# A change to a kernel

A Trainium2 kernel in raw Bass. Each change is traced through the code before it is run; then its result is given, and at the end why.

## The inputs

From the reference program:

~~~python
kernel_name = 'mk_conv_preact_d2_conv_nchw32_f63137'
_drawn_inputs = setup_inputs
def setup_inputs(seed: int = 0):
    np.random.seed(seed)
    _w = jnp.asarray
    def _rec_inputs():
        import jax
        import jax.numpy as jnp
        _gk = jax.random.key(seed)
        x = 7.22e-05 + 1 * jax.random.normal(jax.random.fold_in(_gk, 1), (4, 32, 256, 256), jnp.float32)
        return x
    x = _rec_inputs()
    def _L0_conv_setup():
        import jax, jax.numpy as jnp
        import numpy as np
        PI = np.pi
        EPS_A = 0.0001
        def _frft_1d(x, a):
            a = jnp.clip(a, EPS_A, 2.0 - EPS_A)
            N = x.shape[-1]
            x = jnp.fft.ifftshift(x, axes=-1)
            alpha = a * PI / 2.0
            tan_a2 = jnp.tan(a * PI / 4.0)
            sin_a = jnp.sin(alpha)
            n = jnp.arange(N, dtype=jnp.float32) - N // 2
            c1 = jnp.exp(-1j * PI * n ** 2 * tan_a2 / N)
            c2 = jnp.exp(-1j * PI * n ** 2 / (N * sin_a))
            y = jnp.fft.ifft(jnp.fft.fft(x * c1, axis=-1) * c2, axis=-1)
            y = y * c1 / jnp.sqrt(jnp.abs(sin_a) + 1e-12)
            return jnp.fft.fftshift(y, axes=-1)
        def _frft2d(x, ax, ay):
            y = _frft_1d(x, ay)
            y = jnp.swapaxes(_frft_1d(jnp.swapaxes(y, -1, -2), ax), -1, -2)
            return y
        key = jax.random.key(seed)
        kx, = jax.random.split(key, 1)
        B, C, H, W = (4, 32, 256, 256)
        x = jax.random.normal(kx, (B, C, H, W), dtype=jnp.float32)
        alpha = jnp.float32(0.5)
        w = jnp.zeros((C, 2 * C), dtype=jnp.float32)
        w = w.at[jnp.arange(C), jnp.arange(C)].set(1.0)
        return {'x': x, 'alpha': alpha, 'w': w}
    _L0_conv_all = _L0_conv_setup()
    _L0_conv_in = {k: v for k, v in _L0_conv_all.items() if k in ('alpha', 'w', )}
    del _L0_conv_all
    def _L1_conv_setup():
        import jax, jax.numpy as jnp
        import numpy as np
        key = jax.random.key(seed)
        k1, k2 = jax.random.split(key)
        x = jax.random.normal(k1, (8, 32, 252, 252), dtype=jnp.float32)
        weight = jax.random.normal(k2, (32, 32, 5, 5), dtype=jnp.float32)
        return {'x': x, 'weight': weight}
    _L1_conv_all = _L1_conv_setup()
    _L1_conv_in = {k: v for k, v in _L1_conv_all.items() if k in ('weight', )}
    del _L1_conv_all
    return {
        "x": x,
        "L0_conv_alpha": _L0_conv_in["alpha"],
        "L0_conv_w": _L0_conv_in["w"],
        "L1_conv_weight": _L1_conv_in["weight"],
    }
def setup_inputs(seed=0):
    import zlib
    import numpy as np
    out = dict(_drawn_inputs(seed))
    spreads = {}
    factors = {}
    for name, (base, spread) in spreads.items():
        noise = np.random.default_rng([zlib.crc32(name.encode()), seed]).standard_normal(out[name].shape)
        drawn = base * np.exp(spread * noise) if base else spread * noise
        out[name] = jnp.asarray(drawn.astype(out[name].dtype))
    for name, factor in factors.items():
        out[name] = (out[name] * factor).astype(out[name].dtype)
    return out
~~~

## The kernel

This version passes the check below. Parts that the changes do not touch are left out, as marked.

~~~python
from contextlib import ExitStack
import numpy as np
import concourse.bass as bass
from concourse import mybir
P = 128
F32 = mybir.dt.float32
F16 = mybir.dt.float16
I32 = mybir.dt.int32
ALU = mybir.AluOpType
ACT = mybir.ActivationFunctionType
AX_X = mybir.AxisListType.X
PI = float(np.float32(np.pi))
PI_LOW = float(np.pi - np.float64(np.float32(np.pi)))
HALF_PI = float(np.float32(np.pi / 2))
HALF_PI_LOW = float(np.pi / 2 - np.float64(np.float32(np.pi / 2)))
TWO_PI_A = 6.28125
TWO_PI_B = float(np.float32(2 * np.pi - TWO_PI_A))
TWO_PI_C = float(np.float32(2 * np.pi - TWO_PI_A - np.float64(np.float32(2 * np.pi - TWO_PI_A))))
ROUND = 12582912.0
X_SCALE = 64.0
G_SCALE = 4096.0
ROW_SCALE = 64.0
W_SCALE = 128.0
EPS = 1e-5
def frft_conv_kernel(nc, x, alpha, grid_sq, dft_cos, dft_sin, mix_w, conv_w, tap, quad_mean, out, pol_dram, x1_dram):
    B, C, H, W = x.shape
    Q = P // C
    NB = H // P
    EW, OW = W // 2 + 1, W // 2 - 1
    NBLK = H // Q
    WP = W + 4
    KT = 5
    CB = 5
    NCH = B * C
# ... lines 35 to 39 left out
    RAWS = 6
# ... lines 41 to 48 left out
    with ExitStack() as ctx:
        def sb(name, shape, dt=F32):
            return ctx.enter_context(nc.sbuf_tensor(name, shape, dt))
        psum = ctx.enter_context(nc.psum_tensor("psum", [P, 8, 512], F32))
# ... lines 53 to 55 left out
        dft = arena[:, 0:1024].rearrange("p (s k m) -> p s k m", s=2, k=2)
        kern = arena[:, 1024:3072].rearrange("p (s k n) -> p s k n", s=2, k=2)
        part_tmp = arena[:, 3072:6144].rearrange("p (i n) -> p i n", n=256)
        parts = arena[:, 6144:7680].rearrange("p (j n) -> p j n", j=3)
        g_sum = arena[:, 7680:8192]
        grid = arena[:, 8192:8712].rearrange("p (i n) -> p i n", i=2)
# ... lines 62 to 66 left out
        Grow = sb("Grow", [P, 2, NB, 2, H], F16)
        Gcol = sb("Gcol", [P, 2, 3 * (EW + OW)], F16)
        Gmid = sb("Gmid", [P, 2 * EW], F16)
        Gfull = sb("Gfull", [P, 2, NB, 3, H], F16)
        mid = sb("mid", [1, 2, 3, EW], F16)
# ... lines 72 to 76 left out
        mixw = sb("mixw", [P, 2, P])
        convw = sb("convw", [P, 2, 2, 3, KT, P], F16)
        convw_raw = sb("convw_raw", [P, 3, KT, P])
        tapm = sb("tapm", [P, 2, P])
        quadm = sb("quadm", [P, P])
        ones = sb("ones", [P, P])
        tiny = sb("tiny", [P, 1])
        x1t = sb("x1t", [P, 2, CB + 1, WP])
        conv_in = sb("conv_in", [P, 2, 2, CB + 1, WP], F16)
        outs = sb("outs", [P, 2, 2, W])
        ang_s = sb("ang_s", [P, 3, 3])
        sc = sb("sc", [P, 16])
        bst1 = sb("bst1", [P, 8, 6])
        mv1 = sb("mv1", [P, 2, 2])
        gw1 = sb("gw1", [P, 4, 2])
        gn1 = sb("gn1", [P, 2, 4])
# ... lines 93 to 99 stand in the diff
            gn2_v gn2_p gn2_read gn2_a gn2_done link2 w_ready
            xc_in0 xc_in1 xc_n xc_pad xc_extra xc_dif xc_hi xc_lo cv_mm cv_part cv_free cv_out0 cv_out1""".split()
        names += [f"{n}{i}" for n in ("pol_in", "res_in", "x1_out") for i in range(SLOTS)] + [f"raw_in{i}" for i in range(RAWS)]
        S = {n: ctx.enter_context(nc.semaphore(n)) for n in names}
# ... lines 104 to 106 left out
        def channel(m):
            return 0 <= m < NCH
# ... lines 109 to 112 left out
        def group_at(n, first):
            s, r = divmod(n - first, 4)
            return s if r == 0 and 0 <= s < NGROUP else None
# ... lines 116 to 140 left out
        def gcol_part(j):
            base, first, n = GCOL[j]
            part = parts[:, j, :].rearrange("p (i n) -> p i n", i=2)[:, :, first:first + n]
            return (part, *(Gcol[:, t, base + n:base + 3 * n].rearrange("p (i n) -> p i n", i=2) for t in range(2)))
        g_rows = [full.rearrange("p (i n) -> p i n", i=2) for full in (g_sum, parts[:, 2, :])]
        def minus_im(j):
            base, _, n = GCOL[j]
            return [Gcol[:, t, base:base + n] for t in range(2)]
        block = ctx.enter_context(nc.Block())
        @block.sync
# ... lines 151 to 162 stand in the diff
                else:
# ... lines 164 to 179 stand in the diff
                    sp.wait_ge(S[f"pol_out{k}"], loads(b * C + C - 4 + k, 4))
                wait(sp, "mix_mm", u - SLOTS + 1)
                sp.dma_start(polin[:, s].rearrange("p j t w -> p (j t w)"), pol_units[b, :, 4 * W * r:4 * W * (r + 1)])\
                    .then_inc(S[f"pol_in{s}"], 16)
                if u >= SLOTS:
                    sp.wait_ge(S[f"x1_out{s}"], stored(u - SLOTS))
                    sp.wait_ge(S["st2_done"], u - SLOTS + 1)
                sp.dma_start(res[:, s].rearrange("p j w -> p (j w)"), x_units[b, :, 2 * W * r:2 * W * (r + 1)])\
                    .then_inc(S[f"res_in{s}"], 16)
            def store_x1(u):
                b, r, s = u // NU, u % NU, u % SLOTS
                sp.wait_ge(S["x1_done"], u + 1)
# ... lines 192 to 195 left out
                for q, k, j, of in copies(r):
                    sp.dma_start(x1_blocks[b, :, q, k, :], res[of::Q, s, j, :]).then_inc(S[f"x1_out{s}"], 16)
            def store_pol(m):
                sp.wait_ge(S["ang_done"], m + 1)
                sp.dma_start(pol_rows[m], pol[:, m % 4].rearrange("p h t w -> p h (t w)")).then_inc(S[f"pol_out{m % 4}"], 16)
            def load_mid(m):
                sp.wait_ge(S["z_lo"], m + 1)
                wait(sp, "s2_mm", m - 1)
                for gt in range(2):
                    sp.dma_start(Zmid[4 * gt:4 * gt + 4, m % 2, :], Z[0:1, m % 2, 1].rearrange("p t i r -> p (t i r)")).then_inc(S[f"zmid_in{m % 2}"], 16)
            def load_chunk(k):
                cb, e = divmod(k, NCHUNK)
                if e == 0:
                    for s in range(SLOTS):
                        sp.wait_ge(S[f"x1_out{s}"], stored(max(u for u in range((cb + 1) * NU) if u % SLOTS == s)))
                wait(sp, "xc_lo", k - 1)
                sp.dma_start(x1t[:, k % 2, 0:CB, 1:1 + W], x1_dram[cb, :, 4 * e:4 * e + CB, :]).then_inc(S[f"xc_in{k % 2}"], 16)
            def store_out(k):
                cb, e = divmod(k, NCHUNK)
                for h in range(2):
                    sp.wait_ge(S["cv_free"], 2 * k + h + 1)
                    for j in range(2):
                        r = 16 * e + 8 * j + 4 * h
                        sp.dma_start(out[cb, :, r:r + Q, :], outs[:, h, j, :]).then_inc(S[f"cv_out{h}"], 16)
# ... lines 220 to 226 stand in the diff
                    load_chunk(chunk_at(n, 4))
                for u in units_at(n + 2):
                    load_unit(u)
                if channel(n) and not wide(n):
                    load_mid(n)
                if channel(n - 4):
# ... lines 233 to 237 left out
                if n % 2 and 2 * RAWS <= n + 13 < NCH:
                    load_raw((n + 13) // 2)
                if stat2_at(n, -8):
                    load_weights(stat2_at(n, -8))
            for h in range(2):
                sp.wait_ge(S[f"cv_out{h}"], 32 * B * NCHUNK)
        @block.gpsimd
        def _(pool):
# ... lines 246 to 255 stand in the diff
                    part, hi, lo = gcol_part(j)
                    ins = G.tensor_tensor(lo, part, hi, ALU.subtract)
                ins.then_inc(S["gcol_lo"], 1)
            def channel_lo(m):
                p, c = divmod(m, 2)
                pool.wait_ge(S["raw_hi"], m + 1)
                if wide(m):
                    G.tensor_tensor(split[:, p % 2, 1, :, c], row_halves(m), split[:, p % 2, 0, :, c], ALU.subtract)\
# ... lines 264 to 267 left out
                G.tensor_tensor(lo, f, hi, ALU.subtract).then_inc(S["raw_lo"], 1)
# ... lines 269 to 273 left out
            def chunk_differences(k):
                buf = x1t[:, k % 2]
                pool.wait_ge(S["xc_pad"], k + 1)
                G.tensor_tensor(buf[:, 5, :], buf[:, 2, :], buf[:, 3, :], ALU.subtract).then_inc(S["xc_extra"], 1)
                G.tensor_tensor(buf[:, 0, :], buf[:, 0, :], buf[:, 1, :], ALU.subtract)
                pool.wait_ge(S["xc_extra"], k + 1)
                G.tensor_tensor(buf[:, 2:5:2, :], buf[:, 2:5:2, :], buf[:, 1:4:2, :], ALU.subtract).then_inc(S["xc_dif"], 1)
            def chunk_lo(k):
                pool.wait_ge(S["xc_hi"], k + 1)
                G.tensor_tensor(conv_in[:, k % 2, 1], x1t[:, k % 2], conv_in[:, k % 2, 0], ALU.subtract).then_inc(S["xc_lo"], 1)
            def sum_of_squares(m):
                pool.wait_ge(S["sq_done"], m + 1)
                G.tensor_tensor(sq[:, m % 2, 0], sq[:, m % 2, 0], sq[:, m % 2, 1], ALU.add).then_inc(S["sum_done"], 1)
            def quotient(m):
                d = sq[:, m % 2, 0]
                pool.wait_ge(S["rec_done"], m + 1)
                G.tensor_tensor(sq[:, m % 2, 1], rec[:, m % 2:m % 2 + 1, :].to_broadcast([P, 2, W]), d[:, ::-1, :], ALU.mult)\
                    .then_inc(S["q_done"], 1)
                pool.wait_ge(S["q_done"], m + 1)
                G.tensor_tensor(pol[:, m % 4, :, 1, :], trf[:, m % 4, :, 0, :], sq[:, m % 2, 1], ALU.mult).then_inc(S["u_done"], 1)
            def denominator(m):
                pool.wait_ge(S["r_done"], m + 1)
                G.tensor_tensor(sq[:, m % 2, 0], sq[:, m % 2, 1], pol[:, m % 4, :, 0, :], ALU.add).then_inc(S["d_done"], 1)
# ... lines 297 to 302 stand in the diff
                    sum_of_squares(n - 2)
                if chunk_at(n, 2) is not None:
                    chunk_differences(chunk_at(n, 2))
                if chunk_at(n, 1) is not None:
                    chunk_lo(chunk_at(n, 1))
                if channel(n - 3):
                    quotient(n - 3)
                if channel(n - 2):
                    denominator(n - 2)
                if channel(n + 2):
                    channel_lo(n + 2)
                if n % 2 and channel(n + 3):
                    normalise_pair((n + 3) // 2)
        @block.scalar
        def _(act):
            A = nc.scalar
            act.wait_ge(S["setup_v"], 1)
# ... lines 320 to 333 stand in the diff
                    ins = A.copy(hi, part)
                ins.then_inc(S["gcol_hi"], 1)
            def folded_table_minus():
                act.wait_ge(S["gcol_lo"], 1)
                for j in range(2):
                    _, hi, lo = gcol_part(j)
                    for im, to in zip((hi[:, 1, :], lo[:, 1, :]), minus_im(j)):
                        ins = A.activation(to, im, ACT.Copy, scale=-1.0)
                ins.then_inc(S["gcol_ready"], 1)
            def root_of_variance1(s):
                act.wait_ge(S["st1_v"], 3 * s + 3)
                A.activation(gw1[:, 1, :], gw1[:, 0, :], ACT.Sqrt).then_inc(S["st1_a"], 1)
            def root_of_variance2(b):
                g = gn2[:, b % 2]
                act.wait_ge(S["gn2_v"], 4 * b + 3)
                A.activation(g[:, 5:6], g[:, 4:5], ACT.Sqrt).then_inc(S["gn2_a"], 1)
            def channel_hi(m):
                p, c = divmod(m, 2)
                wait(act, "s1_mm", 2 * p - 2)
                if wide(m):
                    act.wait_ge(S["norm_done"], p + 1)
                    A.copy(split[:, p % 2, 0, :, c], row_halves(m)).then_inc(S["raw_hi"], 1)
# ... lines 356 to 364 left out
            def odd_part(m):
# ... lines 366 to 368 left out
                A.copy(trf[:, m % 4, :, :, 0:EW:EW - 1], psum[:, 2:4, 0:2 * EW]
                       .rearrange("p j (i w) -> p j i w", i=2)[:, :, :, 0:EW:EW - 1]).then_inc(S["odd_done"], 1)
# ... lines 371 to 376 left out
            def root(m):
# ... lines 378 to 380 left out
                A.activation(sq[:, m % 2, 1], trf[:, m % 4, :, 1, :], ACT.Abs).then_inc(S["r_done"], 1)
            def angle(m):
                act.wait_ge(S["u_done"], m + 1)
                A.activation(pol[:, m % 4, :, 1, :], pol[:, m % 4, :, 1, :], ACT.Arctan)
                A.activation(trf[:, m % 4, :, 1, :], trf[:, m % 4, :, 1, :], ACT.Sign).then_inc(S["sgn_done"], 1)
            def normalise_x1(k):
# ... lines 387 to 389 left out
                A.activation(x1t[:, k % 2, 0:CB, 1:1 + W], x1t[:, k % 2, 0:CB, 1:1 + W], ACT.Identity,
                             bias=gn2[:, b % 2, 12:13], scale=gn2[:, b % 2, 11:12]).then_inc(S["xc_n"], 1)
            def chunk_hi(k):
                act.wait_ge(S["xc_dif"], k + 1)
                wait(act, "cv_mm", 3 * k - 3)
                A.copy(conv_in[:, k % 2, 0], x1t[:, k % 2]).then_inc(S["xc_hi"], 1)
            def rows_out(k, h):
                b = k // NCHUNK
                act.wait_ge(S["cv_mm"], 3 * k + 2 * h + 1)
                wait(act, f"cv_out{h}", 32 * k)
# ... lines 400 to 405 stand in the diff
                    folded_table_minus()
                if group_at(n, -3) is not None:
                    root_of_variance1(group_at(n, -3))
                if stat2_at(n, 3) is not None:
                    root_of_variance2(stat2_at(n, 3))
                if channel(n - 2):
                    squares(n - 2)
                if chunk_at(n, -2) is not None:
                    rows_out(chunk_at(n, -2), 1)
                if channel(n - 4):
                    angle(n - 4)
                if channel(n):
                    rows_hi(n)
                if channel(n - 2):
# ... lines 420 to 426 left out
                if chunk_at(n, -1) is not None:
                    rows_out(chunk_at(n, -1), 0)
                if chunk_at(n, 3) is not None:
                    normalise_x1(chunk_at(n, 3))
        @block.vector
        def _(dve):
            V = nc.vector
            chain = [0]
            def link(ins):
# ... lines 436 to 535 stand in the diff
            def channel_stats(m):
                p, c = divmod(m, 2)
                dve.wait_ge(S[f"raw_in{p % RAWS}"], loads(p, RAWS))
                V.bn_stats(bst1[:, m % 8, :], raw[:, p % RAWS, c].rearrange("p k w -> p (k w)")).then_inc(S["st1_bn"], 1)
            mean, var, root1, work1 = gw1[:, 2, :], gw1[:, 0, :], gw1[:, 1, :], gw1[:, 3, :]
            def spread1(s):
                dve.wait_ge(S["st1_bn"], 4 * s + 4)
                for g in range(2):
                    k = 4 * (s % 2) + 2 * g
                    ins = V.bn_aggr(mv1[:, g, :], bst1[:, k:k + 2, :].rearrange("p c s -> p (c s)"))
                ins.then_inc(S["st1_v"], 1)
            def mean1(s):
                dve.wait_ge(S["st1_p"], 2 * s + 1)
                V.tensor_copy(mean, sums1[:, 0:4:2])
                V.tensor_copy(var, sums1[:, 1:4:2]).then_inc(S["st1_read"], 1)
                dve.wait_ge(S["st1_read"], s + 1)
                link1(V.tensor_tensor(work1, mv1[:, :, 0], mean, ALU.subtract), s, 1)
                V.tensor_tensor(work1, work1, work1, ALU.mult).then_inc(S["st1_v"], 1)
            def var1(s):
                dve.wait_ge(S["st1_p"], 2 * s + 2)
                ins = V.scalar_tensor_tensor(var, sums1_sq, EPS, var, ALU.add, ALU.add)
                ins.then_inc(S["st1_v"], 1)
            def scale1(s):
                k = 2 * (s % 2)
                dve.wait_ge(S["st1_a"], s + 1)
                link1(V.reciprocal(work1, root1), s, 2)
                link1(V.tensor_tensor(work1, work1, var, ALU.mult), s, 3)
                link1(V.tensor_tensor(work1, work1, root1, ALU.add), s, 4)
                link1(V.tensor_scalar(work1, work1, 0.5, None, ALU.mult), s, 5)
# ... lines 565 to 570 stand in the diff
                    wait(dve, "raw_lo", 2 * (p - 2) + 2)
                dve.wait_ge(S["norm_done"], p + 1)
                a = raw[:, s].rearrange("p c k w -> p (c k) w")
                e = fold[:, k].rearrange("p f c k w -> p f (c k) w")
                V.tensor_copy(e[:, :, :, 0].rearrange("p f n -> p n f"), a[:, :, 0:P + 1:P])
                V.tensor_tensor(e[:, 0, :, 1:P], a[:, :, 1:P], a[:, :, W - 1:P:-1], ALU.add)
                V.tensor_tensor(e[:, 1, :, 1:P], a[:, :, 1:P], a[:, :, W - 1:P:-1], ALU.subtract).then_inc(S["fold_done"], 1)
            def rows_lo(m):
                dve.wait_ge(S["z_hi"], m + 1)
                V.tensor_tensor(Z[:, m % 2, :, 1].rearrange("p f i r -> p f (i r)"), psum[:, 0:2, :],
                                Z[:, m % 2, :, 0].rearrange("p f i r -> p f (i r)"), ALU.subtract).then_inc(S["z_lo"], 1)
            def full_rows(m):
                dve.wait_ge(S["s2_mm"], m + 1)
                wait(dve, "ang_done", m - 3)
                V.tensor_copy(trf[:, m % 4].rearrange("p j i w -> p j (i w)"), psum[:, 2:4, :]).then_inc(S["y_free"], 1)
            def butterflies(m):
# ... lines 587 to 590 left out
                V.tensor_tensor(trf[:, m % 4, :, :, W - 1:EW - 1:-1], ev, od, ALU.subtract).then_inc(S["y_free"], 1)
            def reciprocal(m):
                dve.wait_ge(S["p_done"], m + 1)
                V.reciprocal(rec[:, m % 2], rec[:, m % 2]).then_inc(S["rec_done"], 1)
            def sum_of_squares(m):
                dve.wait_ge(S["sq_done"], m + 1)
                V.tensor_tensor(sq[:, m % 2, 0], sq[:, m % 2, 0], sq[:, m % 2, 1], ALU.add).then_inc(S["sum_done"], 1)
            def signed_angle(m):
                dve.wait_ge(S["sgn_done"], m + 1)
                V.scalar_tensor_tensor(pol[:, m % 4, :, 1, :], pol[:, m % 4, :, 1, :], float(np.pi / 4), trf[:, m % 4, :, 1, :],
                                       ALU.subtract, ALU.mult).then_inc(S["ang_done"], 1)
# ... lines 602 to 609 left out
            def pad_x1(k):
# ... lines 611 to 613 left out
                V.tensor_copy(buf[:, 0:CB, W + 1:W + 3], buf[:, 0:CB, W - 1:W - 3:-1]).then_inc(S["xc_pad"], 1)
            def add_middle(k):
                b = k // NCHUNK
                dve.wait_ge(S["cv_mm"], 3 * k + 2)
                for h in range(2):
                    dve.wait_ge(S["cv_part"], 2 * k + h + 1)
                    V.scalar_tensor_tensor(outs[:, h], psum[:, 6, :].rearrange("p (j w) -> p j w", j=2), gn2[:, b % 2, 9:10],
                                           outs[:, h], ALU.mult, ALU.add).then_inc(S["cv_free"], 1)
# ... lines 622 to 640 left out
            def scale2(b):
# ... lines 642 to 647 left out
                V.tensor_tensor(wmax[:, 1:2], wmax[:, 0:1], g[:, 10:11], ALU.add).then_inc(S["gn2_v"], 1)
# ... lines 649 to 651 left out
                dve.wait_ge(S["w_in"], 16 * (b + 1))
                V.scalar_tensor_tensor(convw_raw[:, 0:2, 3, :], tapm[:, :, :], g[:, 10:11], convw_raw[:, 0:2, 3, :],
                                       ALU.mult, ALU.add).then_inc(S["link2"], 1)
# ... lines 655 to 665 left out
            def weights(b):
                g, to = gn2[:, b % 2], convw[:, b % 2]
                wait(dve, "cv_mm", 3 * NCHUNK * (b - 1))
                V.tensor_scalar(to[:, 0], convw_raw[:, :, :, :], g[:, 14:15], None, ALU.mult).then_inc(S["w_ready"], 1)
                dve.wait_ge(S["w_ready"], 2 * b + 1)
                V.scalar_tensor_tensor(to[:, 1], convw_raw[:, :, :, :], g[:, 14:15], to[:, 0], ALU.mult, ALU.subtract)\
                    .then_inc(S["w_ready"], 1)
                V.tensor_copy(g[:, 15:16], g[:, 14:15]).then_inc(S["link2"], 1)
            for n in range(FIRST, LAST + 2):
# ... lines 675 to 683 stand in the diff
                if stat2_at(n, 1) is not None:
                    mean2(stat2_at(n, 1))
                if stat2_at(n, 2) is not None:
                    var2(stat2_at(n, 2))
                if channel(n - 3):
                    reciprocal(n - 3)
                if stat2_at(n, 3) is not None:
# ... lines 691 to 693 left out
                if channel(n - 2) and wide(n - 2):
                    sum_of_squares(n - 2)
                if channel(n):
                    rows_lo(n)
                if channel(n - 4):
                    signed_angle(n - 4)
                if units:
# ... lines 701 to 716 stand in the diff
        @block.tensor
        def _(pe):
            T = nc.tensor
            pe.wait_ge(S["g_ready"], 1)
            for j, r, tables in ((0, 0, (0,)), (1, 0, (1,)), (2, 1, (0, 1))):
                terms = [(t, k) for t in tables for k in range(2)]
                for t, k in terms:
                    ins = T.matmul(psum[:, j, :], dft[:, t, k, P * r:P * r + P], kern[:, t, k, :],
                                   start=(t, k) == terms[0], stop=(t, k) == terms[-1])
            ins.then_inc(S["setup_mm"], 1)
# ... lines 727 to 732 left out
            def sum1(s, k):
                pe.wait_ge(S["st1_v"], 3 * s + 1 + k)
                bank_free()
                if k == 0:
                    ins = T.matmul(sums1, ones[:, :], mv1[:, :, :].rearrange("p g s -> p (g s)"), start=True, stop=True)
                else:
                    ins = T.matmul(sums1_sq, ones[:, :], gw1[:, 3, :], start=True, stop=True)
                ins.then_inc(S["st1_p"], 1)
                sums_read["st1_v"] = 3 * s + 2 + k
# ... lines 742 to 750 left out
            def mix(u):
                s = u % SLOTS
                pe.wait_ge(S[f"pol_in{s}"], loads(u, SLOTS))
                bank_free()
                for t in range(2):
                    ins = T.matmul(psum[:, 4, :], mixw[:, t, :], polin[:, s, :, t, :], start=t == 0, stop=t == 1)
                ins.then_inc(S["mix_mm"], 1)
                mixed[0] += 1
# ... lines 759 to 792 left out
            def conv_part(k, j):
# ... lines 794 to 798 left out
                for n, mine in ((0, passes), (1, passes[:cut])) if j == 0 else ((1, passes[cut:]), (2, passes)):
# ... lines 800 to 806 left out
                    for kx, xt, wt in mine:
                        ins = T.matmul(psum[:, 5 + n, :], convw[:, b % 2, wt, (0, 2, 1)[n], kx, :],
                                       conv_in[:, k % 2, xt, blocks, 4 - kx:4 - kx + W],
# ... lines 810 to 815 stand in the diff
                if n == 1:
                    pe.wait_ge(S["gfull_ready"], 1)
                if n == WIDE + 1:
                    pe.wait_ge(S["gcol_ready"], 1)
                    pe.wait_ge(S["mid_in"], 16 * 16)
                if channel(n):
                    first(n)
                if units:
# ... lines 824 to 837 stand in the diff
                        sum2(stat2_at(n, after), k)
def kernel(**inputs):
    import concourse.bacc as bacc
    from concourse.bass_utils import run_bass_kernel_spmd
    f32 = mybir.dt.float32
    x = np.ascontiguousarray(inputs["x"])
    B, C, H, W = x.shape
    Q = P // C
    w0 = np.asarray(inputs["L0_conv_w"])
    w1 = np.asarray(inputs["L1_conv_weight"])
    KT = w1.shape[-1]
    mix_w = np.zeros((P, 2, P), w0.dtype)
    for q in range(Q):
        for part in range(2):
            mix_w[q::Q, part, q::Q] = w0[:, part * C:(part + 1) * C].T
    conv_w = np.zeros((P, 2, KT, P), w1.dtype)
    tap = np.zeros((P, 2, P), np.float32)
# ... lines 855 to 862 left out
    quad_mean = ((group[:, None] == group[None, :]) / (2.0 * Q)).astype(np.float32)
# ... lines 864 to 881 left out
~~~

## The check

Each version is built for the chip and then run in the instruction-level simulator with its race detector on. The run must end, and the outputs must be finite and agree with the reference within bounds. A version can fail by a data race, a semaphore race, a deadlock, NaN or inf, wrong values, a read of memory that it has not written, or a refusal by the build. The simulator fills memory that was never written with NaN and refuses most reads of bytes that still belong to an earlier tile. The race detector takes semaphore waits and drains, with what follows from them, as order. Queue order serves between TensorE's matmuls and transposes, except in the row-tile case below; on another engine it does not order a compute instruction's write after an earlier compute instruction's read, whatever the distance. It also counts as data races, when nothing orders them, two engines on one PSUM bank and 32-partition quadrant, reads included; two matmuls from different row tiles of one tiling mode into one bank and quadrant; and two Pool instructions in which different Q7 cores both read or both write the same 16 partitions, the cores being counted from each operand's start partition. A wait on an engine's compute instruction covers its earlier compute instructions. Most reads of SBUF or PSUM bytes last written under another tensor's name are refused, padding included.

## Change 1, to the kernel above

~~~diff
--- before.py
+++ after.py
@@ -93,7 +93,7 @@
         bst2 = sb("bst2", [P, NU, 6])
         gn2 = sb("gn2", [P, 2, 16])
         wmax = sb("wmax", [P, 3])
-        names = """consts_in w_in setup_p setup_v setup_a setup_mm g_ready parts_done gcol_hi gcol_lo gcol_ready gfull_hi gfull_lo gfull_ready sum_ready mid_in link
+        names = """consts_in dft_in mats_in w_in setup_p setup_v setup_a setup_mm g_ready parts_done gcol_hi gcol_lo gcol_ready gfull_hi gfull_lo gfull_ready sum_ready mid_in link
             st1_bn st1_v st1_p st1_read st1_a link1 norm_done fold_done raw_hi raw_lo
             s1_mm z_hi z_lo zmid_in0 zmid_in1 s2_mm odd_done y_free sq_done sum_done r_done d_done p_done rec_done q_done u_done sgn_done ang_done
             pol_out0 pol_out1 pol_out2 pol_out3 mix_mm x1_done st2_done
@@ -151,12 +151,8 @@
         def _(sp):
             sp.dma_start(grid[:, 0, :], grid_sq).then_inc(S["consts_in"], 16)
             sp.dma_start(sc[:, 0:1], alpha.to_broadcast([P, 1])).then_inc(S["consts_in"], 16)
-            sp.dma_start(dft[:, 0, :, :], dft_cos.rearrange("(k p) m -> p k m", p=P)).then_inc(S["consts_in"], 16)
-            sp.dma_start(dft[:, 1, :, :], dft_sin.rearrange("(k p) m -> p k m", p=P)).then_inc(S["consts_in"], 16)
-            sp.dma_start(mixw[:, :, :], mix_w).then_inc(S["consts_in"], 16)
-            sp.dma_start(tapm[:, :, :], tap).then_inc(S["consts_in"], 16)
-            sp.dma_start(quadm[:, :], quad_mean).then_inc(S["consts_in"], 16)
-            sp.dma_start(convw_raw[:, 0:2], conv_w).then_inc(S["w_in"], 16)
+            sp.dma_start(dft[:, 0, :, :], dft_cos.rearrange("(k p) m -> p k m", p=P)).then_inc(S["dft_in"], 16)
+            sp.dma_start(dft[:, 1, :, :], dft_sin.rearrange("(k p) m -> p k m", p=P)).then_inc(S["dft_in"], 16)
             def load_raw(p):
                 if wide(2 * (p - RAWS)):
                     wait(sp, "raw_lo", 2 * (p - RAWS) + 2)
@@ -164,16 +160,14 @@
                     wait(sp, "fold_done", p - RAWS + 1 - WIDE // 2)
                 g = p % (C // 2)
                 sp.dma_start(raw[:, p % RAWS], x_rows[p // (C // 2), :, 2 * g:2 * g + 2]).then_inc(S[f"raw_in{p % RAWS}"], 16)
-            for p in range(RAWS):
+            load_raw(0)
+            load_raw(1)
+            sp.dma_start(convw_raw[:, 0:2], conv_w).then_inc(S["w_in"], 16)
+            sp.dma_start(mixw[:, :, :], mix_w).then_inc(S["mats_in"], 16)
+            sp.dma_start(tapm[:, :, :], tap).then_inc(S["mats_in"], 16)
+            sp.dma_start(quadm[:, :], quad_mean).then_inc(S["mats_in"], 16)
+            for p in range(2, RAWS):
                 load_raw(p)
-            sp.wait_ge(S["g_ready"], 2)
-            sp.wait_ge(S["setup_p"], 1)
-            for gt in range(2):
-                for ri in range(2):
-                    for zt in range(2):
-                        r = 4 * gt + 2 * zt + ri
-                        sp.dma_start(Gmid[r:r + 1, 0:EW], mid[0:1, gt, 2 * ri, :]).then_inc(S["mid_in"], 16)
-                        sp.dma_start(Gmid[r:r + 1, EW:2 * EW], mid[0:1, gt, 1 - ri, :]).then_inc(S["mid_in"], 16)
             def load_unit(u):
                 b, r, s = u // NU, u % NU, u % SLOTS
                 for k in range(4):
@@ -220,7 +214,15 @@
             def load_weights(b):
                 sp.wait_ge(S["w_ready"], 2 * b)
                 sp.dma_start(convw_raw[:, 0:2], conv_w).then_inc(S["w_in"], 16)
+            def load_gmid(r):
+                gt, zt, ri = r // 4, r // 2 % 2, r % 2
+                sp.dma_start(Gmid[r:r + 1, 0:EW], mid[0:1, gt, 2 * ri, :]).then_inc(S["mid_in"], 16)
+                sp.dma_start(Gmid[r:r + 1, EW:2 * EW], mid[0:1, gt, 1 - ri, :]).then_inc(S["mid_in"], 16)
             for n in range(FIRST, LAST + 2):
+                if 8 <= n < 16:
+                    sp.wait_ge(S["g_ready"], 2)
+                    sp.wait_ge(S["setup_p"], 1)
+                    load_gmid(n - 8)
                 if units_at(n - 1):
                     store_x1(units_at(n - 1)[1])
                 if chunk_at(n, 4) is not None:
@@ -246,10 +248,11 @@
             G = nc.gpsimd
             G.memset(Zmid[:, :, :], 0.0)
             G.memset(Gmid[:, :], 0.0).then_inc(S["setup_p"], 1)
-            pool.wait_ge(S["gfull_hi"], 1)
-            for k, rows in enumerate(g_rows):
-                ins = G.tensor_tensor(Gfull[:, 1, k, 1:3, :], rows, Gfull[:, 0, k, 1:3, :], ALU.subtract)
-            ins.then_inc(S["gfull_lo"], 1)
+            def full_table_lo():
+                pool.wait_ge(S["gfull_hi"], 1)
+                for k, rows in enumerate(g_rows):
+                    ins = G.tensor_tensor(Gfull[:, 1, k, 1:3, :], rows, Gfull[:, 0, k, 1:3, :], ALU.subtract)
+                ins.then_inc(S["gfull_lo"], 1)
             def folded_table_lo():
                 pool.wait_ge(S["gcol_hi"], 1)
                 for j in range(2):
@@ -297,6 +300,8 @@
                 pool.wait_ge(S["d_done"], m + 1)
                 G.tensor_tensor(rec[:, m % 2], sq[:, m % 2, 0, 0], sq[:, m % 2, 0, 1], ALU.mult).then_inc(S["p_done"], 1)
             for n in range(FIRST, LAST + 1):
+                if n == 0:
+                    full_table_lo()
                 if n == 5:
                     folded_table_lo()
                 if channel(n - 2) and not wide(n - 2):
@@ -320,14 +325,21 @@
             A.activation(grid[:, 0, :], grid[:, 1, :], ACT.Sin).then_inc(S["setup_a"], 1)
             act.wait_ge(S["setup_v"], 2)
             A.activation(grid[:, 1, :], grid[:, 1, :], ACT.Sin).then_inc(S["setup_a"], 1)
-            act.wait_ge(S["sum_ready"], 1)
-            for k, rows in enumerate(g_rows):
-                ins = A.copy(Gfull[:, 0, k, 1:3, :], rows)
-            ins.then_inc(S["gfull_hi"], 1)
-            act.wait_ge(S["gfull_lo"], 1)
-            for t in range(2):
-                ins = A.activation(Gfull[:, t, :, 0, :], Gfull[:, t, :, 2, :], ACT.Copy, scale=-1.0)
-            ins.then_inc(S["gfull_ready"], 1)
+            act.wait_ge(S["setup_v"], 3)
+            act.wait_ge(S["setup_mm"], 1)
+            for j in range(3):
+                ins = A.activation(part_tmp[:, 4 * j + 1, :], psum[:, j, 0:256], ACT.Copy, scale=sc[:, 14 + j // 2:15 + j // 2])
+            ins.then_inc(S["setup_a"], 1)
+            def full_table_hi():
+                act.wait_ge(S["sum_ready"], 1)
+                for k, rows in enumerate(g_rows):
+                    ins = A.copy(Gfull[:, 0, k, 1:3, :], rows)
+                ins.then_inc(S["gfull_hi"], 1)
+            def full_table_minus():
+                act.wait_ge(S["gfull_lo"], 1)
+                for t in range(2):
+                    ins = A.activation(Gfull[:, t, :, 0, :], Gfull[:, t, :, 2, :], ACT.Copy, scale=-1.0)
+                ins.then_inc(S["gfull_ready"], 1)
             def folded_table_hi():
                 for j in range(2):
                     part, hi, lo = gcol_part(j)
@@ -400,6 +412,9 @@
                 A.activation(outs[:, h], psum[:, 5 + 2 * h, :].rearrange("p (j w) -> p j w", j=2), ACT.Identity,
                              bias=gn2[:, b % 2, 8:9], scale=gn2[:, b % 2, 9:10]).then_inc(S["cv_part"], 1)
             for n in range(FIRST, LAST + 2):
+                if n == 0:
+                    full_table_hi()
+                    full_table_minus()
                 if n == 4:
                     folded_table_hi()
                 if n == 6:
@@ -436,100 +451,6 @@
                 chain[0] += 1
                 ins.then_inc(S["link"], 1)
                 dve.wait_ge(S["link"], chain[0])
-            V.memset(ones[:, :], 1.0 / P)
-            V.memset(tiny[:, :], 2.0 ** -60)
-            dve.wait_ge(S["consts_in"], 16 * 7)
-            a = sc[:, 1:2]
-            link(V.tensor_scalar(a, sc[:, 0:1], float(np.float32(1e-4)), float(np.float32(2.0 - 1e-4)), ALU.max, ALU.min))
-            y, z, acc = ang_s[:, 0, :], ang_s[:, 1, :], ang_s[:, 2, :]
-            link(V.tensor_scalar(sc[:, 2:3], a, PI, None, ALU.mult))
-            link(V.tensor_scalar(y[:, 0:1], sc[:, 2:3], 0.5, None, ALU.mult))
-            link(V.tensor_scalar(y[:, 1:2], sc[:, 2:3], 0.25, None, ALU.mult))
-            link(V.tensor_scalar(y[:, 2:3], y[:, 1:2], -1.0, HALF_PI, ALU.mult, ALU.add))
-            link(V.tensor_scalar(y[:, 2:3], y[:, 2:3], HALF_PI_LOW, None, ALU.add))
-            link(V.tensor_scalar(sc[:, 3:4], y[:, 0:1], -1.0, PI, ALU.mult, ALU.add))
-            link(V.tensor_scalar(sc[:, 3:4], sc[:, 3:4], PI_LOW, None, ALU.add))
-            link(V.tensor_tensor(y[:, 0:1], y[:, 0:1], sc[:, 3:4], ALU.min))
-            link(V.tensor_tensor(z, y, y, ALU.mult))
-            fact = [-1 / 6, 1 / 120, -1 / 5040, 1 / 362880, -1 / 39916800, 1 / 6227020800, -1 / 1307674368000]
-            link(V.tensor_scalar(acc, z, fact[6], fact[5], ALU.mult, ALU.add))
-            for f in fact[4::-1]:
-                link(V.tensor_tensor(acc, acc, z, ALU.mult))
-                link(V.tensor_scalar(acc, acc, f, None, ALU.add))
-            link(V.tensor_tensor(acc, acc, z, ALU.mult))
-            link(V.tensor_tensor(acc, acc, y, ALU.mult))
-            link(V.tensor_tensor(acc, acc, y, ALU.add))
-            link(V.reciprocal(sc[:, 4:5], acc[:, 2:3]))
-            link(V.tensor_tensor(sc[:, 5:6], acc[:, 1:2], sc[:, 4:5], ALU.mult))
-            link(V.tensor_scalar(sc[:, 6:7], acc[:, 0:1], float(W), None, ALU.mult))
-            link(V.reciprocal(sc[:, 7:8], sc[:, 6:7]))
-            link(V.tensor_scalar(sc[:, 8:9], acc[:, 0:1], 1e-12, None, ALU.add))
-            link(V.reciprocal(sc[:, 9:10], sc[:, 8:9]))
-            link(V.tensor_scalar(mixw[:, 0, :], mixw[:, 0, :], sc[:, 9:10], 1.0 / (ROW_SCALE * G_SCALE), ALU.mult, ALU.mult))
-            link(V.tensor_scalar(mixw[:, 1, :], mixw[:, 1, :], -2.0 / float(np.pi), None, ALU.mult))
-            th, kk = grid[:, 0, :], grid[:, 1, :]
-            link(V.tensor_scalar(th, th, PI, None, ALU.mult))
-            link(V.tensor_scalar(th[:, 0:2], th[:, 0:2], sc[:, 5:6], 1.0 / W, ALU.mult, ALU.mult))
-            link(V.tensor_scalar(th[:, 4:260], th[:, 4:260], sc[:, 5:6], 1.0 / W, ALU.mult, ALU.mult))
-            link(V.tensor_scalar(th[:, 2:4], th[:, 2:4], sc[:, 7:8], None, ALU.mult))
-            link(V.tensor_scalar(kk, th, float(1 / (2 * np.pi)), ROUND, ALU.mult, ALU.add))
-            link(V.tensor_scalar(kk, kk, ROUND, None, ALU.subtract))
-            for part in (TWO_PI_A, TWO_PI_B, TWO_PI_C):
-                link(V.scalar_tensor_tensor(th, kk, -part, th, ALU.mult, ALU.add))
-            V.tensor_scalar(kk, th, 3.1415925, -3.1415925, ALU.min, ALU.max).then_inc(S["setup_v"], 1)
-            dve.wait_ge(S["setup_a"], 1)
-            dve.wait_ge(S["setup_v"], 1)
-            link(V.scalar_tensor_tensor(kk, kk, -1.0, kk, ALU.mult, ALU.max))
-            V.tensor_scalar(kk, kk, -1.0, HALF_PI, ALU.mult, ALU.add).then_inc(S["setup_v"], 1)
-            dve.wait_ge(S["setup_a"], 2)
-            sin_, cos_ = th, kk
-            link(V.tensor_scalar(sc[:, 10:12], sin_[:, 2:4], -1.0, None, ALU.mult))
-            for t in range(2):
-                for k in range(2):
-                    V.tensor_scalar(kern[:, t, k, 0:256], dft[:, t, k, :], cos_[:, 2 + k:3 + k], None, ALU.mult)
-                    ins = V.tensor_scalar(kern[:, t, k, 256:512], dft[:, t, k, :], sc[:, 10 + k:11 + k], None, ALU.mult)
-            ins.then_inc(S["g_ready"], 1)
-            link(V.tensor_scalar(sc[:, 12:14], cos_[:, 0:2], G_SCALE / W, None, ALU.mult))
-            link(V.tensor_scalar(sc[:, 14:16], sin_[:, 0:2], G_SCALE / W, None, ALU.mult))
-            dve.wait_ge(S["w_in"], 16)
-            V.tensor_reduce(wmax[:, 2:3], convw_raw[:, 0:2], mybir.AxisListType.XYZ, ALU.min)
-            link(V.tensor_reduce(wmax[:, 0:1], convw_raw[:, 0:2], mybir.AxisListType.XYZ, ALU.max))
-            V.scalar_tensor_tensor(wmax[:, 0:1], wmax[:, 2:3], -1.0, wmax[:, 0:1], ALU.mult, ALU.max)
-            dve.wait_ge(S["setup_mm"], 1)
-            rc, rs = cos_[:, 4:260], sin_[:, 4:260]
-            work = [[part_tmp[:, 4 * j + n, :] for n in range(4)] + [parts[:, j, 0:256], parts[:, j, 256:512]]
-                    for j in range(3)]
-            for j, (t0, t1, ur, ui, gr, gi) in enumerate(work):
-                V.tensor_scalar(t0, psum[:, j, 0:256], sc[:, 12 + j // 2:13 + j // 2], None, ALU.mult)
-                ins = V.tensor_scalar(t1, psum[:, j, 0:256], sc[:, 14 + j // 2:15 + j // 2], None, ALU.mult)
-            link(ins)
-            for j, (t0, t1, ur, ui, gr, gi) in enumerate(work):
-                V.scalar_tensor_tensor(ur, psum[:, j, 256:512], sc[:, 14 + j // 2:15 + j // 2], t0, ALU.mult, ALU.add)
-                ins = V.scalar_tensor_tensor(ui, psum[:, j, 256:512], sc[:, 12 + j // 2:13 + j // 2], t1,
-                                             ALU.mult, ALU.subtract)
-            link(ins)
-            for t0, t1, ur, ui, gr, gi in work:
-                V.tensor_tensor(gr, ur, rc, ALU.mult)
-                V.tensor_tensor(t1, ui, rs, ALU.mult)
-                V.tensor_tensor(gi, ui, rc, ALU.mult)
-                ins = V.tensor_tensor(t0, ur, rs, ALU.mult)
-            link(ins)
-            for t0, t1, ur, ui, gr, gi in work:
-                V.tensor_tensor(gr, gr, t1, ALU.add)
-                ins = V.tensor_tensor(gi, gi, t0, ALU.subtract)
-            ins.then_inc(S["parts_done"], 1)
-            dve.wait_ge(S["parts_done"], 1)
-            link(V.tensor_tensor(g_sum, parts[:, 0, :], parts[:, 1, :], ALU.add))
-            rows = g_rows
-            for j in range(2):
-                ins = V.tensor_scalar(Grow[:, 0, j], rows[j], ROW_SCALE / G_SCALE, None, ALU.mult)
-            ins.then_inc(S["sum_ready"], 1)
-            link(V.tensor_copy(mid[0:1, 0, 0:2, :], rows[1][0:1, :, 0:EW]))
-            V.tensor_tensor(mid[0:1, 1, 0:2, :], rows[1][0:1, :, 0:EW], mid[0:1, 0, 0:2, :], ALU.subtract)
-            for j in range(2):
-                ins = V.scalar_tensor_tensor(Grow[:, 1, j], rows[j], ROW_SCALE / G_SCALE, Grow[:, 0, j], ALU.mult, ALU.subtract)
-            link(ins)
-            V.tensor_scalar(mid[0:1, :, 2, :], mid[0:1, :, 1, :], -1.0, None, ALU.mult).then_inc(S["g_ready"], 1)
             def link1(ins, s, n):
                 ins.then_inc(S["link1"], 1)
                 dve.wait_ge(S["link1"], s * LINKS1 + n)
@@ -565,6 +486,105 @@
                 link1(V.reciprocal(gn1[:, 0, k:k + 2], work1), s, 6)
                 V.scalar_tensor_tensor(gn1[:, 1, k:k + 2], mean, -1.0, gn1[:, 0, k:k + 2], ALU.mult, ALU.mult)\
                     .then_inc(S["link1"], 1)
+            V.memset(ones[:, :], 1.0 / P)
+            V.memset(tiny[:, :], 2.0 ** -60)
+            dve.wait_ge(S["consts_in"], 16 * 2)
+            a = sc[:, 1:2]
+            link(V.tensor_scalar(a, sc[:, 0:1], float(np.float32(1e-4)), float(np.float32(2.0 - 1e-4)), ALU.max, ALU.min))
+            y, z, acc = ang_s[:, 0, :], ang_s[:, 1, :], ang_s[:, 2, :]
+            link(V.tensor_scalar(sc[:, 2:3], a, PI, None, ALU.mult))
+            link(V.tensor_scalar(y[:, 0:1], sc[:, 2:3], 0.5, None, ALU.mult))
+            link(V.tensor_scalar(y[:, 1:2], sc[:, 2:3], 0.25, None, ALU.mult))
+            link(V.tensor_scalar(y[:, 2:3], y[:, 1:2], -1.0, HALF_PI, ALU.mult, ALU.add))
+            link(V.tensor_scalar(y[:, 2:3], y[:, 2:3], HALF_PI_LOW, None, ALU.add))
+            link(V.tensor_scalar(sc[:, 3:4], y[:, 0:1], -1.0, PI, ALU.mult, ALU.add))
+            link(V.tensor_scalar(sc[:, 3:4], sc[:, 3:4], PI_LOW, None, ALU.add))
+            link(V.tensor_tensor(y[:, 0:1], y[:, 0:1], sc[:, 3:4], ALU.min))
+            link(V.tensor_tensor(z, y, y, ALU.mult))
+            fact = [-1 / 6, 1 / 120, -1 / 5040, 1 / 362880, -1 / 39916800, 1 / 6227020800, -1 / 1307674368000]
+            link(V.tensor_scalar(acc, z, fact[6], fact[5], ALU.mult, ALU.add))
+            for f in fact[4::-1]:
+                link(V.tensor_tensor(acc, acc, z, ALU.mult))
+                link(V.tensor_scalar(acc, acc, f, None, ALU.add))
+            link(V.tensor_tensor(acc, acc, z, ALU.mult))
+            link(V.tensor_tensor(acc, acc, y, ALU.mult))
+            link(V.tensor_tensor(acc, acc, y, ALU.add))
+            link(V.reciprocal(sc[:, 4:5], acc[:, 2:3]))
+            link(V.tensor_tensor(sc[:, 5:6], acc[:, 1:2], sc[:, 4:5], ALU.mult))
+            link(V.tensor_scalar(sc[:, 6:7], acc[:, 0:1], float(W), None, ALU.mult))
+            link(V.reciprocal(sc[:, 7:8], sc[:, 6:7]))
+            link(V.tensor_scalar(sc[:, 8:9], acc[:, 0:1], 1e-12, None, ALU.add))
+            link(V.reciprocal(sc[:, 9:10], sc[:, 8:9]))
+            th, kk = grid[:, 0, :], grid[:, 1, :]
+            link(V.tensor_scalar(th, th, PI, None, ALU.mult))
+            link(V.tensor_scalar(th[:, 0:2], th[:, 0:2], sc[:, 5:6], 1.0 / W, ALU.mult, ALU.mult))
+            link(V.tensor_scalar(th[:, 4:260], th[:, 4:260], sc[:, 5:6], 1.0 / W, ALU.mult, ALU.mult))
+            link(V.tensor_scalar(th[:, 2:4], th[:, 2:4], sc[:, 7:8], None, ALU.mult))
+            link(V.tensor_scalar(kk, th, float(1 / (2 * np.pi)), ROUND, ALU.mult, ALU.add))
+            link(V.tensor_scalar(kk, kk, ROUND, None, ALU.subtract))
+            for part in (TWO_PI_A, TWO_PI_B, TWO_PI_C):
+                link(V.scalar_tensor_tensor(th, kk, -part, th, ALU.mult, ALU.add))
+            V.tensor_scalar(kk, th, 3.1415925, -3.1415925, ALU.min, ALU.max).then_inc(S["setup_v"], 1)
+            dve.wait_ge(S["setup_a"], 1)
+            dve.wait_ge(S["setup_v"], 1)
+            link(V.scalar_tensor_tensor(kk, kk, -1.0, kk, ALU.mult, ALU.max))
+            V.tensor_scalar(kk, kk, -1.0, HALF_PI, ALU.mult, ALU.add).then_inc(S["setup_v"], 1)
+            dve.wait_ge(S["setup_a"], 2)
+            sin_, cos_ = th, kk
+            link(V.tensor_scalar(sc[:, 10:12], sin_[:, 2:4], -1.0, None, ALU.mult))
+            dve.wait_ge(S["dft_in"], 32)
+            for t in range(2):
+                for k in range(2):
+                    V.tensor_scalar(kern[:, t, k, 0:256], dft[:, t, k, :], cos_[:, 2 + k:3 + k], None, ALU.mult)
+                    ins = V.tensor_scalar(kern[:, t, k, 256:512], dft[:, t, k, :], sc[:, 10 + k:11 + k], None, ALU.mult)
+            ins.then_inc(S["g_ready"], 1)
+            link(V.tensor_scalar(sc[:, 12:14], cos_[:, 0:2], G_SCALE / W, None, ALU.mult))
+            V.tensor_scalar(sc[:, 14:16], sin_[:, 0:2], G_SCALE / W, None, ALU.mult).then_inc(S["setup_v"], 1)
+            for m in range(4):
+                channel_stats(m)
+            spread1(0)
+            dve.wait_ge(S["setup_v"], 3)
+            dve.wait_ge(S["mats_in"], 48)
+            V.tensor_scalar(mixw[:, 0, :], mixw[:, 0, :], sc[:, 9:10], 1.0 / (ROW_SCALE * G_SCALE), ALU.mult, ALU.mult)
+            link(V.tensor_scalar(mixw[:, 1, :], mixw[:, 1, :], -2.0 / float(np.pi), None, ALU.mult))
+            dve.wait_ge(S["setup_mm"], 1)
+            rc, rs = cos_[:, 4:260], sin_[:, 4:260]
+            work = [[part_tmp[:, 4 * j + n, :] for n in range(4)] + [parts[:, j, 0:256], parts[:, j, 256:512]]
+                    for j in range(3)]
+            for j, (t0, t1, ur, ui, gr, gi) in enumerate(work):
+                ins = V.tensor_scalar(t0, psum[:, j, 0:256], sc[:, 12 + j // 2:13 + j // 2], None, ALU.mult)
+            link(ins)
+            mean1(0)
+            dve.wait_ge(S["setup_a"], 3)
+            for j, (t0, t1, ur, ui, gr, gi) in enumerate(work):
+                V.scalar_tensor_tensor(ur, psum[:, j, 256:512], sc[:, 14 + j // 2:15 + j // 2], t0, ALU.mult, ALU.add)
+                ins = V.scalar_tensor_tensor(ui, psum[:, j, 256:512], sc[:, 12 + j // 2:13 + j // 2], t1,
+                                             ALU.mult, ALU.subtract)
+            link(ins)
+            var1(0)
+            for t0, t1, ur, ui, gr, gi in work:
+                V.tensor_tensor(gr, ur, rc, ALU.mult)
+                V.tensor_tensor(t1, ui, rs, ALU.mult)
+                V.tensor_tensor(gi, ui, rc, ALU.mult)
+                ins = V.tensor_tensor(t0, ur, rs, ALU.mult)
+            link(ins)
+            scale1(0)
+            for t0, t1, ur, ui, gr, gi in work:
+                V.tensor_tensor(gr, gr, t1, ALU.add)
+                ins = V.tensor_tensor(gi, gi, t0, ALU.subtract)
+            ins.then_inc(S["parts_done"], 1)
+            dve.wait_ge(S["parts_done"], 1)
+            link(V.tensor_tensor(g_sum, parts[:, 0, :], parts[:, 1, :], ALU.add))
+            rows = g_rows
+            for j in range(2):
+                ins = V.tensor_scalar(Grow[:, 0, j], rows[j], ROW_SCALE / G_SCALE, None, ALU.mult)
+            ins.then_inc(S["sum_ready"], 1)
+            link(V.tensor_copy(mid[0:1, 0, 0:2, :], rows[1][0:1, :, 0:EW]))
+            V.tensor_tensor(mid[0:1, 1, 0:2, :], rows[1][0:1, :, 0:EW], mid[0:1, 0, 0:2, :], ALU.subtract)
+            for j in range(2):
+                ins = V.scalar_tensor_tensor(Grow[:, 1, j], rows[j], ROW_SCALE / G_SCALE, Grow[:, 0, j], ALU.mult, ALU.subtract)
+            link(ins)
+            V.tensor_scalar(mid[0:1, :, 2, :], mid[0:1, :, 1, :], -1.0, None, ALU.mult).then_inc(S["g_ready"], 1)
             def fold_pair(p):
                 k, s = p % 2, p % RAWS
                 if not wide(2 * (p - 2)):
@@ -675,9 +695,9 @@
                 units = units_at(n)
                 if chunk_at(n, 2) is not None:
                     pad_x1(chunk_at(n, 2))
-                if group_at(n, -5) is not None:
+                if group_at(n, -5):
                     mean1(group_at(n, -5))
-                if group_at(n, -4) is not None:
+                if group_at(n, -4):
                     var1(group_at(n, -4))
                 if stat2_at(n, 0) is not None:
                     spread2(stat2_at(n, 0))
@@ -701,16 +721,21 @@
                     add_mixed(units[0])
                 if chunk_at(n, -2) is not None:
                     add_middle(chunk_at(n, -2))
-                if group_at(n, -3) is not None:
+                if group_at(n, -3):
                     scale1(group_at(n, -3))
-                if channel(n + 10):
+                if 4 <= n + 10 < NCH:
                     channel_stats(n + 10)
                 if channel(n - 1):
                     (full_rows if wide(n - 1) else butterflies)(n - 1)
                 if units:
                     add_mixed(units[1])
-                if group_at(n, -7) is not None:
+                if group_at(n, -7):
                     spread1(group_at(n, -7))
+                if n == 2:
+                    dve.wait_ge(S["w_in"], 16)
+                    V.tensor_reduce(wmax[:, 2:3], convw_raw[:, 0:2], mybir.AxisListType.XYZ, ALU.min)
+                    link(V.tensor_reduce(wmax[:, 0:1], convw_raw[:, 0:2], mybir.AxisListType.XYZ, ALU.max))
+                    V.scalar_tensor_tensor(wmax[:, 0:1], wmax[:, 2:3], -1.0, wmax[:, 0:1], ALU.mult, ALU.max)
                 if stat2_at(n, 4) is not None:
                     factor2(stat2_at(n, 4))
                     weights(stat2_at(n, 4))
@@ -810,6 +835,8 @@
                                        start=(kx, xt, wt) == passes[0], stop=(kx, xt, wt) == passes[-1])
                     if n != 1 or j == 1:
                         ins.then_inc(S["cv_mm"], 1)
+            sum1(0, 0)
+            sum1(0, 1)
             pe.wait_ge(S["g_ready"], 2)
             for n in range(FIRST, LAST + 1):
                 units = units_at(n)
@@ -824,14 +851,16 @@
                     mix(units[0])
                 if channel(n - 1):
                     second(n - 1)
-                if units:
-                    mix(units[1])
+                    if units:
+                        mix(units[1])
                 for j in range(2):
                     if chunk_at(n, -j) is not None:
                         conv_part(chunk_at(n, -j), j)
-                if group_at(n, -6) is not None:
+                if units and not channel(n - 1):
+                    mix(units[1])
+                if group_at(n, -6):
                     sum1(group_at(n, -6), 0)
-                if group_at(n, -5) is not None:
+                if group_at(n, -5):
                     sum1(group_at(n, -5), 1)
                 for after, k in ((0, 0), (1, 1), (3, 2)):
                     if stat2_at(n, after) is not None:
~~~

### Trace

1. The hunks, in order.
- Names: `dft_in` and `mats_in` are added.
- SP: constants split across `consts_in` (2 DMAs), `dft_in` (2) and `mats_in` (3). `convw_raw` and the matrices go after `load_raw(0)` and `load_raw(1)`. The 16 `Gmid` DMAs move into the loop for n = 8..15.
- Pool: the `Gfull` low part becomes `full_table_lo`, at n = 0.
- ACT: a new read of `psum[:, j, 0:256]`, banks 0 to 2, into `part_tmp[:, 4j+1]`, scaled by `sc[:, 14:16]`, with a third `setup_a` increment. The `Gfull` work moves to n = 0.
- DVE: setup moves below the group-0 functions, and `channel_stats(0..3)`, `spread1(0)`, `mean1(0)`, `var1(0)` and `scale1(0)` are interleaved with it. The three DVE writes of `t1` from PSUM go. The `wmax` reduction moves to n = 2.
- DVE and PE loops: group 0 is dropped from the group tests. PE runs `sum1(0, 0)` and `sum1(0, 1)` before waiting for `g_ready` 2, and the order of the second `mix` alters.

2. Constant loads. The first DVE wait is `dve.wait_ge(S["consts_in"], 16 * 2)`, and it covers `grid[:, 0]` and `sc[:, 0:1]`, the only two DMAs left on that semaphore. The first read of `dft` on DVE follows `dve.wait_ge(S["dft_in"], 32)`, which is 2 × 16. Does PE read `dft` with no wait of its own? It waits for `g_ready` 1, which DVE raises after its `dft_in` wait, so the load is ordered. `mixw` is scaled after `dve.wait_ge(S["mats_in"], 48)`, which is 3 × 16. The setup loads are complete before use.

3. Moved `wmax` work. `convw_raw[:, 0:2]` is read after `w_in` 16. The second reduction is linked, and that wait also covers the first reduction, which wrote `wmax[:, 2:3]`. The last instruction rewrites `wmax[:, 0:1]` with no increment of its own. Its printed reader, in `scale2`, comes later on DVE. Any waited DVE increment in between covers it, and `factor2` and `scale2` belong to statistics that come much later. Some of those lines are left out. No failure is shown.

4. `Gmid`. For r = 0, `load_gmid(0)` gives gt = 0, zt = 0, ri = 0. For r = 5 it gives gt = 1, zt = 0, ri = 1, and the old formula 4·gt + 2·zt + ri returns 5. For r = 7 all three are 1. Eight calls with two DMAs each raise `mid_in` by 8 × 2 × 16 = 256, which matches PE's wait of 16 × 16. Each call stands behind `g_ready` 2 and `setup_p` 1, so both `mid` and the memset are complete. Could PE's wait at n = WIDE + 1 close a cycle with SP at n = 15? The value of WIDE is left out, so the printed lines cannot settle that.

5. Group 0, tested for a deadlock. DVE's `spread1(0)` raises `st1_v` to 1, PE `sum1(0, 0)` waits for 1 and raises `st1_p` to 1, and `mean1(0)` waits for that. `mean1` raises `st1_v` to 2, and `sum1(0, 1)` raises `st1_p` to 2. `var1(0)` raises `st1_v` to 3. `scale1(0)` then needs `st1_a` 1, which ACT gives in its loop at n = -3 from `act.wait_ge(S["st1_v"], 3 * s + 3)`. Does ACT need later DVE work before that? `full_table_hi` stands at n = 0, so its `sum_ready` wait no longer precedes n = -3. The printed ACT calls before it are inactive. In the loop, `if group_at(n, -5):` skips both None and 0, and the remaining statistics begin with channel 4. The handshake ends.

6. `setup_v` and `setup_a`. DVE raises `setup_v` three times and ACT raises `setup_a` three times, each from one engine. ACT's wait for `setup_v` 3 covers the earlier linked write of `sc[:, 12:14]` as well as `sc[:, 14:16]`. DVE reads `t1` only after `dve.wait_ge(S["setup_a"], 3)`. A pointer scale on ACTIVATE is legal: the Trainium skill, "ScalarE: Activation LUTs", has scale and bias as immediates or per-partition pointers. The SBUF handover closes on `setup_a` 3.

7. The PSUM side of the same split. ACT runs
`act.wait_ge(S["setup_v"], 3)`, `act.wait_ge(S["setup_mm"], 1)`, then, for j = 0, 1, 2, reads `psum[:, j, 0:256]`.
DVE runs
`dve.wait_ge(S["setup_mm"], 1)`, then, for j = 0, 1, 2, `V.tensor_scalar(t0, psum[:, j, 0:256], ...)`.
`psum` is `[P, 8, 512]` in F32, so index j is one whole 2 KiB bank. Both engines read all 128 partitions of banks 0, 1 and 2, that is, all four quadrants.
Does anything put one set of reads before the other? PE's `setup_mm` orders both after the matmuls only. `setup_v` 3 comes from the write of `sc[:, 14:16]`, ahead of DVE's `t0` reads in DVE order, so it says nothing about their completion. `mats_in` concerns a DMA.

8. Later waits, tested against that pair. `link(ins)` after the `t0` loop is seen only by DVE. `mean1(0)` waits for PE's `st1_p` and its own increments, none of which comes from ACT's new block. `dve.wait_ge(S["setup_a"], 3)` does order ACT before DVE's reads of `psum[:, j, 256:512]`, but it stands after the three `t0` reads. ACT waits for no increment raised after those reads before issuing its own. The two read loops are therefore unordered on all three banks.

9. Reads against reads count. The Trainium skill, "PSUM — Partial Sum Buffer", says a ScalarE read and a VectorE read on one bank and quadrant at once raise `PSUM_COLLISION`, even on disjoint columns. Here the bytes are the very same. The old code had DVE make both products, so the pair is new.

10. The rest, briefly. `Gfull` at n = 0: ACT high part, Pool low part, then ACT `full_table_minus`, chained by `gfull_hi` and `gfull_lo`; PE waits for `gfull_ready` at n = 1. Whether another arena view overwrites `g_sum` or `parts` by then depends on lines left out. In the PE loop, each `mix(units[1])` is still issued once, either beside `second` or in the later branch.

11. The fault met first is the unordered ScalarE and VectorE read of PSUM banks 0 to 2 in setup, before the channel loop. It depends on no hidden constant and no schedule orders it. The likely failure is a data race reported by the detector.

Verdict before the run: it fails with a data race (chance of passing: 4 in 100).

### Result

The version failed with a data race.

~~~text
PsumBankConflict: PSUM bank conflict (core 0): Activation READ(psum) and the earlier DVE READ(psum) both use PSUM bank 0, partitions 0-31, and nothing orders them: the earlier instruction is DVE instruction #64 and engine Activation is only synchronized with DVE instructions through #55.
Prior Instruction I-8477 : DVE TensorScalarPtr wait:S[setup_mm]>=1 out=[dt.float32@arena_set+3072:[[9216, 128], [1, 256]]] in=[dt.float32@psum_set:[[4096, 128], [1, 256]], dt.float32@sc_set+12:[[16, 128], [1, 1]]] op0=AluOpType.mult reverse0=False op1=AluOpType.bypass reverse1=False apply_transpose=False is_tensor_scalar_addr=False is_scalar_tensor_tensor=False is_tensor_tensor_scan=False negate_second_output=False 
Current Instruction I-4972 : ACT Activation wait:S[setup_mm]>=1 out=[dt.float32@arena_set+3328:[[9216, 128], [1, 256]]] in=[dt.float32@psum_set:[[4096, 128], [1, 256]], 0, dt.float32@sc_set+14:[[16, 128], [1, 1]], 0] func=ActivationFunctionType.Copy 
~~~

## Trying a fix

Steps 7 and 8 found it. DVE #64 is the first `t0` product, reading bank 0; #55 writes `sc[:, 14:16]` and raises `setup_v` to 3, ACT's last view of DVE. A repair must signal after all three `t0` reads, before ACT reads, leaving `mean1(0)` free to overlap.

~~~diff
--- before.py
+++ after.py
@@ -326,5 +326,5 @@
             act.wait_ge(S["setup_v"], 2)
             A.activation(grid[:, 1, :], grid[:, 1, :], ACT.Sin).then_inc(S["setup_a"], 1)
-            act.wait_ge(S["setup_v"], 3)
+            act.wait_ge(S["setup_v"], 4)
             act.wait_ge(S["setup_mm"], 1)
             for j in range(3):
@@ -554,5 +554,6 @@
             for j, (t0, t1, ur, ui, gr, gi) in enumerate(work):
                 ins = V.tensor_scalar(t0, psum[:, j, 0:256], sc[:, 12 + j // 2:13 + j // 2], None, ALU.mult)
-            link(ins)
+            ins.then_inc(S["setup_v"], 1)
+            dve.wait_ge(S["setup_v"], 4)
             mean1(0)
             dve.wait_ge(S["setup_a"], 3)
~~~

ACT's reads now follow every DVE `t0` read, and `setup_a` 3 already puts them before DVE's second pass over banks 0 to 2. `setup_v` still rises only on DVE, and DVE waits at 3 before raising 4, so no count races; `link` counts itself. ACT owes DVE nothing between these points, so no cycle arises. The remaining risk is a hidden second fault, likely in the moved `Gfull` or `Gmid` work, whose arena neighbours and WIDE are left out. Chance of passing: 83 in 100.

The patched version passed the check.

The run confirms that ordering the ACT reads after the DVE reads ends the conflict, and no second fault shows; the patched version was not run on a chip. The patch cures the fault and keeps the `t1` product on ACT. It gives up the overlap of the two loops even on different banks. The try's "must" was too strict: a signal per bank would also order the pair, and so would moving DVE's wait for `setup_a` 3 ahead of its `t0` reads. ACT may still overlap `mean1(0)`. The doubt about the arena and WIDE rested on left-out lines.

## Why change 1 failed

What decides is that two engines on one PSUM bank and quadrant need an order even when both only read, as the check's rules and the Trainium skill, "PSUM — Partial Sum Buffer", both have it. Before the change DVE made both products, so one queue was the only reader. On a chip, if the reads overlap, that page reports the error and mostly wrong data.

The trace in hindsight. Steps 7 to 9 decided it and hold. Recounted: `mid_in` 8 × 2 × 16 = 256; `dft_in` 2 × 16 = 32; `mats_in` 3 × 16 = 48; three `setup_v` and three `setup_a` increments in the failing version, and four `setup_v` in the patched version. Steps 3, 4 and 10 leaned partly on left-out lines: some of those ahead of the `wmax` reader, WIDE and the arena views. The patched version keeps the later `wmax`, `Gmid` and `Gfull` work and passed, so in the simulator those doubts came to nothing. It also leaves the group-0 statistics where the change put them, with `root_of_variance1(0)` in ACT's loop at n = -3, so the handshake of step 5 ended in that run. The message names bank 0, partitions 0-31; by the code, banks 1 and 2 and the other quadrants lacked an order in the same way.

To carry over. When part of a setup computation moves from the Vector to the Scalar engine, check whether both now access the same PSUM bank and quadrant, reads included, after one matmul semaphore: a shared wait on the producer does not order the two engines against each other.
